# A change to a kernel

A Trainium2 kernel in raw Bass. Each change is traced through the code before it is run; then its result is given, and at the end why.

## The inputs

From the reference program:

~~~python
kernel_name = 'mk_adaln_d1_jaxref_r4_fb3e24'
~~~

The reference program's inputs, by name, type and shape:

~~~text
L0_attn_x: float32 [1, 2048, 512]
L0_attn_Wqkv_w: float32 [1536, 512]
L0_attn_Wqkv_b: float32 [1536]
L0_ffn_gate_w: float32 [32, 512]
L0_ffn_Wg: float32 [32, 512, 192]
L0_ffn_Wu: float32 [32, 512, 192]
L0_ffn_Wd: float32 [32, 192, 512]
L0_ffn_cWg: float32 [16, 512, 128]
L0_ffn_cWu: float32 [16, 512, 128]
L0_ffn_cWd: float32 [16, 128, 512]
L0_c: float32 [1, 512]
L0_wmod: float32 [512, 3072]
~~~

## The kernel

This version passes the check below. Parts that the changes do not touch are left out, as marked.

~~~python
from contextlib import ExitStack
import numpy as np
import concourse.bass as bass
from concourse import mybir
F32 = mybir.dt.float32
F32R = mybir.dt.float32r
F16 = mybir.dt.float16
I32 = mybir.dt.int32
U32 = mybir.dt.uint32
ALU = mybir.AluOpType
ACT = mybir.ActivationFunctionType
AX = mybir.AxisListType
P = 128
T, D = 2048, 512
H, DH = 16, 32
KT = D // P
TT = T // P
CH = 512
NCH = T // CH
EPS = 1e-5
WSLOTS = 4
SWAP = [(i + DH // 2) % DH for i in range(DH)]
def wait_apart(eng, sem, value, passed):
    value = eng.to_reg(value)
    eng.wait_ge(passed, 1)
    eng.wait_ge(sem, value)
def modulation_and_projection(nc, d, keep):
    with ExitStack() as ctx:
        sb = lambda name, shape, dt=F32: ctx.enter_context(nc.sbuf_tensor(name, shape, dt))
        sem = lambda name: ctx.enter_context(nc.semaphore(name))
        pb = lambda name: ctx.enter_context(nc.psum_tensor(name, [P, CH], F32))
        wmod = sb("wmod_sb", [P, WSLOTS, KT, D])
        c_col = sb("c_col", [P, KT])
        silu_c = sb("silu_c", [P, KT])
        silu_cb = sb("silu_cb", [P, KT, P])
        floor_t = sb("floor_t", [P, 2, D])
        w_qkv = sb("w_qkv", [P, KT, 3 * D])
        b_qk = sb("b_qk", [P, 8])
        b_v = sb("b_v", [P, D])
        cos_t = sb("cos_t", [P, T])
        sin_t = sb("sin_t", [P, T])
        x_n = sb("x_n", [P, 4, D])
        stats = sb("stats", [P, 4, 6])
        meanvar = sb("meanvar", [P, 4, 2])
        std = sb("std", [P, 4])
        rstd = sb("rstd", [P, 4])
        h_t = sb("h_t", [P, 2, KT, CH])
        biased = sb("biased", [P, 2, CH])
        swapped = sb("swapped", [P, 2, CH])
        by_cos = sb("by_cos", [P, 2, CH])
        rotated = sb("rotated", [P, 2, CH])
        part_hi = sb("part_hi", [P, 2, CH], F32R)
        part_lo = sb("part_lo", [P, 2, CH], F32R)
        eps_col = sb("eps_col", [P, 1])
        tp = [pb(f"tp{i}") for i in range(2)]
        pj = [pb(f"pj{i}") for i in range(4)]
        pm = [pb(f"pm{i}") for i in range(2)]
# ... lines 58 to 64 stand in the diff
        s_const = sem("constants_set")
        s_silu = sem("silu_done")
        s_sb = sem("silu_spread")
        s_mod = sem("mod_done")
        s_modc = sem("mod_copied")
        s_flo = sem("gate_floor")
        s_st = sem("stats_done")
        s_mv = sem("meanvar_done")
        s_std = sem("std_done")
        s_rs = sem("rstd_done")
        s_xn = sem("x_n_done")
        s_tp = sem("transposed")
        s_ht = sem("h_t_done")
        s_pj = sem("projected")
        s_bi = sem("biased_done")
        s_v = sem("v_done")
        s_sw = sem("swapped_done")
        s_sw2 = sem("sin_done")
        s_cos = sem("cos_done")
        s_rot = sem("rotated_done")
        s_hi = sem("hi_done")
        s_lo = sem("lo_done")
        s_store = [sem(f"parts{i}_stored") for i in range(2)]
        GROUPS = [0, 1, 3, 4, 2, 5]
        JOBS = 8
        block = ctx.enter_context(nc.Block())
        @block.sync
        def _(sp):
            sp.dma_start(c_col[:, :], d["c_col"]).then_inc(s_small, 16)
            sp.dma_start(b_qk[:, :], d["b_qk"]).then_inc(s_small, 16)
            sp.dma_start(b_v[:, :], d["b_v"].partition_broadcast(P)).then_inc(s_small, 16)
            wm = d["wmod"].rearrange("(k p) (g n) -> g p k n", p=P, n=D)
            xs = d["x"].rearrange("(c t p) n -> c p t n", p=P, t=4)
            sp.dma_start(x_all[:, 0:4], xs[0]).then_inc(s_x0, 16)
            for i, g in enumerate(GROUPS[:2]):
# ... lines 100 to 106 stand in the diff
            for c in range(1, NCH):
                sp.dma_start(x_all[:, 4 * c:4 * c + 4], xs[c]).then_inc(s_x, 16)
            for i, g in enumerate(GROUPS[2:], 2):
                if i >= WSLOTS:
                    sp.wait_ge(s_mod, i - WSLOTS + 1)
                sp.dma_start(wmod[:, i % WSLOTS], wm[g]).then_inc(s_wmod[g], 16)
            with sp.Fori(0, NCH) as c:
                for j in range(JOBS):
                    s, o = divmod(j, KT)
                    rows = slice(o * P, (o + 1) * P)
                    sp.wait_ge(s_hi, c * JOBS + j + 1)
                    sp.dma_start(d["qk_parts"][0, s, rows, bass.ds(c * CH, CH)], part_hi[:, j % 2].bitcast(F32)).then_inc(s_store[j % 2], 16)
                    sp.wait_ge(s_lo, c * JOBS + j + 1)
                    sp.dma_start(d["qk_parts"][1, s, rows, bass.ds(c * CH, CH)], part_lo[:, j % 2].bitcast(F32)).then_inc(s_store[j % 2], 16)
            for b in range(2):
                sp.wait_ge(s_store[b], NCH * JOBS * 16)
        @block.gpsimd
        def _(pool):
            nc.gpsimd.memset(ident[:, :], 0.0).then_inc(s_const, 1)
            pool.wait_ge(s_const, 1)
            nc.gpsimd.affine_select(out=ident[:, :], in_=ident[:, :], compare_op=ALU.not_equal, fill=1.0,
                                    base=0, pattern=[[-1, P]], channel_multiplier=1).then_inc(s_const, 1)
            nc.gpsimd.memset(v_all[:, :, :, DH:DH + 1], 1.0).then_inc(s_const, 1)
            nc.gpsimd.memset(eps_col[:, :], EPS).then_inc(s_const, 1)
            pool.wait_ge(s_silu, 1)
            nc.gpsimd.tensor_copy(silu_cb[:, :, :], silu_c[:, :].unsqueeze(2).to_broadcast([P, KT, P])).then_inc(s_sb, 1)
            pool.wait_ge(s_tab, 16 * 8)
            with pool.Fori(0, NCH) as c:
                for j in range(JOBS):
                    wait_apart(pool, s_bi, c * JOBS + j + 1, s_tab)
                    if j >= 2:
                        pool.wait_ge(s_rot, c * JOBS + j - 1)
                    nc.gpsimd.tensor_tensor(by_cos[:, j % 2], biased[:, j % 2], cos_t[:, bass.ds(c * CH, CH)],
                                            ALU.mult).then_inc(s_cos, 1)
                pool.wait_ge(s_rot, c * JOBS + JOBS)
        @block.scalar
        def _(act):
# ... lines 144 to 173 stand in the diff
                dve.wait_ge(s_mod, 5 + i)
                nc.vector.tensor_scalar(floor_t[:, 0], pm[i][:, :], -1.0, 0.25, ALU.mult, ALU.max).then_inc(s_flo, 1)
                nc.vector.tensor_scalar(floor_t[:, 1], pm[i][:, :], 0.25, None, ALU.max).then_inc(s_flo, 1)
                dve.wait_ge(s_flo, 6 * i + 2)
                nc.vector.tensor_tensor(floor_t[:, 1], floor_t[:, 1], floor_t[:, 0], ALU.max).then_inc(s_flo, 1)
                dve.wait_ge(s_flo, 6 * i + 3)
                nc.vector.tensor_scalar(floor_t[:, 0], pm[i][:, :], 0.0, 2.0, ALU.is_ge, ALU.mult).then_inc(s_flo, 1)
                dve.wait_ge(s_flo, 6 * i + 4)
                nc.vector.tensor_scalar(floor_t[:, 0], floor_t[:, 0], -1.0, None, ALU.add).then_inc(s_flo, 1)
# ... lines 183 to 190 stand in the diff
                for t in range(4):
                    wait_apart(dve, s_st, c * 4 + t + 1, s_x0)
                    last = nc.vector.bn_aggr(meanvar[:, t], stats[:, t])
                last.then_inc(s_mv, 1)
                dve.wait_ge(s_std, c + 1)
                nc.vector.reciprocal(rstd[:, :], std[:, :]).then_inc(s_rs, 1)
                dve.wait_ge(s_rs, c + 1)
                for t in range(4):
# ... lines 199 to 247 stand in the diff
                    for k in range(KT):
# ... lines 249 to 254 stand in the diff
                pe.wait_ge(s_wmod[g], 16)
                for k in range(KT):
# ... lines 257 to 288 stand in the diff
MASK = -56576.0
def block_pairs():
    return [(h, c, kt) for h in range(2) for c in range(NCH) for kt in range(0, 4 * c + 4, 2)]
def first_query(c, kt):
    return 0 if c == 0 and kt == 1 else max(0, (kt - 4 * c) * P)
def pv_until(k):
    return 40 * (k // NCH) + 2 * (k % NCH + 1) * (k % NCH + 2)
def max_units():
    return [(i, c, CH if c < i // 4 else (i % 4 + 1) * P) for i in range(TT) for c in range(i // 4 + 1)]
SLOTS = block_pairs()
UNITS = max_units()
LAST_OF_CHUNK = [n for n, (i, c, _) in enumerate(UNITS) if i % 4 == 3 and c == i // 4]
N_S = len(SLOTS)
N_BLK = 2 * N_S
KEEP_P = 8
PV_LAG = 2
FOLD_LAG = 4
UNIT_FROM, UNIT_TO = 5, N_S - 3
def max_items():
    out = []
    for n in range(len(UNITS)):
        out.append(("unit", n))
        out += [("rows", cq) for cq, last in enumerate(LAST_OF_CHUNK) if n == last + 3]
    return out + [("rows", NCH - 1)]
ITEMS = max_items()
N_I = len(ITEMS)
ROWS_ITEM = [ITEMS.index(("rows", cq)) for cq in range(NCH)]
def items_of(slot):
    last = [N_I - 1] if slot == N_S - 1 else []
    span = UNIT_TO - UNIT_FROM + 1
    return [y for y in range(N_I - 1) if UNIT_FROM + y * span // (N_I - 1) == slot] + last
def ended_chunk(slot):
    h, c, kt = SLOTS[slot]
    return NCH * h + c if kt == 4 * c + 2 else None
def attention(nc, d, keep):
    with ExitStack() as ctx:
        sb = lambda name, shape, dt=F32: ctx.enter_context(nc.sbuf_tensor(name, shape, dt))
        sem = lambda name: ctx.enter_context(nc.semaphore(name))
        pb = lambda name, shape: ctx.enter_context(nc.psum_tensor(name, shape, F32))
        ident, v_all, x_all, gate_row = (keep[n] for n in ("ident", "v_all", "x_all", "gate_row"))
        rows = QK_ROWS + 2
        q_st = [[sb(f"q_st{b}{h}", [rows, T], F32R) for h in range(2)] for b in range(2)]
        k_st = [[sb(f"k_st{b}{h}", [rows, T], F32R) for h in range(2)] for b in range(2)]
        v_h = [sb(f"v_h{h}", [P, TT, DH + 1]) for h in range(2)]
        probs = sb("probs", [P, KEEP_P, CH])
        o_t = sb("o_t", [P, 2, CH])
        ident16 = sb("ident16", [P, P], F16)
        mask16 = sb("mask16", [P, P], F16)
        fold = sb("fold", [P, DH + 1])
        max_part = sb("max_part", [P, 2, TT, NCH])
        max_q = sb("max_q", [P, 2, 4])
        neg_hi = sb("neg_hi", [P, 2, 4], F32R)
# ... lines 341 to 343 left out
        out_h = sb("out_h", [P, 4, DH])
        s_bank = pb("s_bank", [P, 2, CH])
        m_bank = pb("m_bank", [P, 2, 2, CH])
        o_bank = pb("o_bank", [P, 2, CH])
        s_cst = sem("constants_set2")
        s_zero = sem("o_bank_zeroed")
        s_ld = [[sem(f"stack{b}{h}_loaded") for h in range(2)] for b in range(2)]
# ... lines 351 to 356 left out
        s_mrow = [sem(f"neg_rows{c}_placed") for c in range(NCH)]
# ... lines 358 to 368 left out
        MASKED = [n for n, (h, c, kt) in enumerate(SLOTS) if kt >= 4 * c]
        @block.sync
        def _(sp):
            parts = d["qk_parts"]
            def load(pair, b, h):
                order = [(0, 0), (0, 1), (1, 0)] if h == 0 else [(0, 1), (0, 0), (1, 0)]
                for r, (qp, kp) in enumerate(order):
                    src = bass.ds((pair * 2 + h) * DH, DH)
                    sp.dma_start(q_st[b][h][r * DH:(r + 1) * DH, :].bitcast(F32), parts[qp, 0, src, :]).then_inc(s_ld[b][h], 16)
                    sp.dma_start(k_st[b][h][r * DH:(r + 1) * DH, :].bitcast(F32), parts[kp, 1, src, :]).then_inc(s_ld[b][h], 16)
            def place_max(pair, b, cq):
                sp.wait_ge(s_red, pair * N_I + ROWS_ITEM[cq] + 1)
                for h in range(2):
                    for part in range(2):
                        r = h * 8 + part * 4
                        sp.dma_start(q_st[b][h][QK_ROWS + part:QK_ROWS + part + 1, cq * CH:(cq + 1) * CH].bitcast(F32),
# ... lines 385 to 400 left out
            for cq in range(NCH):
                place_max(0, 0, cq)
            with sp.Fori(0, PAIRS // 2 - 1) as it:
# ... lines 404 to 406 left out
            for c in range(NCH):
                sp.wait_ge(s_mrow[c], PAIRS * 64)
        @block.gpsimd
        def _(pool):
            def copy_v(head, h):
                nc.gpsimd.tensor_copy(v_h[h][:, :, :], v_all[:, :, bass.ds(head, 1), :].rearrange("p t o w -> p t (o w)")
# ... lines 413 to 421 left out
            nc.gpsimd.affine_select(out=fold[:, :], in_=fold[:, :], compare_op=ALU.not_equal, fill=1.0,
                                    base=0, pattern=[[-1, DH + 1]], channel_multiplier=1).then_inc(s_cst, 1)
            pool.wait_ge(s_cst, 6)
            nc.gpsimd.affine_select(out=fold[:, :], in_=fold[:, :], compare_op=ALU.not_equal, fill=1.0,
                                    base=-P // 2, pattern=[[-1, DH + 1]], channel_multiplier=1).then_inc(s_cst, 1)
# ... lines 427 to 429 left out
            def step(st, first, last):
                for n in MASKED:
# ... lines 432 to 440 left out
                    if c == 0 and kt == 2:
                        if h == 0 and not first:
# ... lines 443 to 448 left out
            with pool.Fori(0, PAIRS // 2 - 1) as it:
# ... lines 450 to 453 left out
        def _(act):
            def copy_o(st, k, first):
                act.wait_ge(s_pv, st * N_BLK + pv_until(k))
                if not (first and k < 2):
                    act.wait_ge(s_comb, 8 * st + k - 1)
                nc.scalar.activation(o_t[:, k % 2], o_bank[:, k % 2], ACT.Copy).then_inc(s_oe, 1)
            def step(st, first, last):
                for n in range(N_S):
                    h, c, kt = SLOTS[n]
                    for j in range(2):
                        blk = 2 * n + j
                        act.wait_ge(s_s, st * N_BLK + blk + 1)
                        if not (first and blk < KEEP_P):
                            act.wait_ge(s_pv, st * N_BLK + blk - KEEP_P + 1)
                        q0 = first_query(c, kt + j)
                        nc.scalar.activation(probs[:, blk % KEEP_P, q0:], s_bank[:, blk % 2, q0:], ACT.Exp,
                                             scale=DH ** -0.5).then_inc(s_exp, 1)
                    if n >= PV_LAG and ended_chunk(n - PV_LAG) is not None:
                        copy_o(st, ended_chunk(n - PV_LAG), first)
                    if n == PV_LAG - 1 and not first:
                        copy_o(st - 1, 2 * NCH - 1, False)
                if last:
                    copy_o(st, 2 * NCH - 1, first)
            act.wait_ge(s_zero, 1)
            step(0, True, False)
            with act.Fori(0, PAIRS // 2 - 1) as it:
# ... lines 480 to 483 left out
        def _(dve):
# ... lines 485 to 488 left out
            def max_of_chunk(pair, cq):
                m = pair * NCH + cq
# ... lines 491 to 494 left out
                nc.vector.tensor_scalar(neg_hi[:, :, :], max_q[:, :, :], -1.0, None, ALU.mult).then_inc(s_nh, 1)
                dve.wait_ge(s_nh, m + 1)
                nc.vector.tensor_copy(neg_cols[:, :, 0], neg_hi[:, :, :]).then_inc(s_nc, 1)
                nc.vector.scalar_tensor_tensor(neg_cols[:, :, 1], max_q[:, :, :], -1.0, neg_hi[:, :, :], ALU.mult,
                                               ALU.subtract).then_inc(s_nc, 1)
            def copy_rows(pair, y, cq, first):
# ... lines 501 to 503 left out
                elif not first:
                    dve.wait_ge(s_mrow[cq + 2], pair * 64)
                nc.vector.tensor_copy(neg_rows[:, cq % 2], m_bank[0:16, y % 2, 0, 0:P]).then_inc(s_red, 1)
            def item(pair, y, first):
                what, arg = ITEMS[y]
                if what == "rows":
                    copy_rows(pair, y, arg, first)
# ... lines 511 to 514 left out
            def normalize(st, k, head):
                h, c = divmod(k, 4)
                dve.wait_ge(s_comb, 8 * st + k + 1)
                o = o_bank[:, k % 2, 0:4 * (DH + 1)].rearrange("p (i w) -> p i w", i=4)
                nc.vector.reciprocal(rden[:, :], o[:, :, DH]).then_inc(s_rd, 1)
                dve.wait_ge(s_rd, 8 * st + k + 1)
                nc.vector.tensor_tensor(out_h[:, :, :], o[:, :, 0:DH], rden[:, :].unsqueeze(2).to_broadcast([P, 4, DH]),
                                        ALU.mult).then_inc(s_norm, 1)
                dve.wait_ge(s_norm, 8 * st + k + 1)
                cols = bass.ds(head * DH, DH)
                nc.vector.tensor_tensor(out_h[:, :, :], out_h[:, :, :], gate_row[:, 0:1, cols].to_broadcast([P, 4, DH]),
                                        ALU.mult).then_inc(s_og, 1)
                dve.wait_ge(s_og, 8 * st + k + 1)
                nc.vector.tensor_tensor(x_all[:, 4 * c:4 * c + 4, cols], x_all[:, 4 * c:4 * c + 4, cols], out_h[:, :, :],
                                        ALU.add).then_inc(s_x2, 1)
# ... lines 530 to 536 left out
            def step(st, first, last):
                for what, arg in timeline(first, last):
                    if what == "item":
                        item(st + 1, arg, False)
                    elif what == "fold":
                        normalize(st, arg, 2 * st + arg // NCH)
                    elif what == "fold before":
                        normalize(st - 1, arg, 2 * st - 2 + arg // NCH)
            step(0, True, False)
            with dve.Fori(0, PAIRS // 2 - 1) as it:
# ... lines 547 to 550 left out
        def _(pe):
            def unit(pair, b, y, u):
# ... lines 553 to 555 left out
                for h in range(2):
                    r = slice(h * DH, (h + 1) * DH)
                    last = nc.tensor.matmul(m_bank[:, y % 2, h, 0:w], q_st[b][h][r, i * P:(i + 1) * P],
                                            k_st[b][h][r, c * CH:c * CH + w], start=True, stop=True)
# ... lines 560 to 564 left out
            def item(pair, b, y, first):
                if not (first and y < 2):
# ... lines 567 to 570 left out
                else:
                    pe.wait_ge(s_nc, 2 * (pair * NCH + arg) + 2)
                    nc.tensor.transpose(m_bank[0:16, y % 2, 0, 0:P], neg_cols[:, :, :, :].rearrange("p h s i -> p (h s i)"),
                                        ident[:, :]).then_inc(s_max, 1)
            def scores(st, s, n, first):
                h, c, kt = SLOTS[n]
                for j in range(2):
                    blk = 2 * n + j
                    if not (first and blk < 2):
                        pe.wait_ge(s_exp, st * N_BLK + blk - 1)
                    q0 = first_query(c, kt + j)
                    nc.tensor.matmul(s_bank[:, blk % 2, q0:], k_st[s][h][:, (kt + j) * P:(kt + j + 1) * P],
                                     q_st[s][h][:, c * CH + q0:(c + 1) * CH], start=True, stop=True).then_inc(s_s, 1)
            def pv(st, n, first):
                h, c, kt = SLOTS[n]
                k = NCH * h + c
# ... lines 587 to 591 left out
                if kt == 0:
                    if c == 0:
                        pe.wait_ge(s_vh, 2 * st + h + 1)
                    if not (first and k < 2):
                        pe.wait_ge(s_norm, 8 * st + k - 1)
                for j in range(2):
                    q0 = first_query(c, kt + j)
                    last = nc.tensor.matmul(o_bank[64 * j:64 * j + DH + 1, k % 2, q0:], v_h[h][:, kt + j, :],
                                            probs[:, (2 * n + j) % KEEP_P, q0:], start=(kt == 0), stop=(kt == 4 * c + 2))
                    last.then_inc(s_pv, 1)
            def fold_o(st, k):
                pe.wait_ge(s_oe, 8 * st + k + 1)
                for i in range(4):
                    last = nc.tensor.matmul(o_bank[:, k % 2, i * (DH + 1):(i + 1) * (DH + 1)], o_t[:, k % 2, i * P:(i + 1) * P],
# ... lines 606 to 613 left out
            def step(st, s, first, last, loaded):
                for what, arg in timeline(first, last):
                    if what == "scores":
# ... lines 617 to 619 left out
                        scores(st, s, arg, first)
                    elif what == "pv":
                        pv(st, arg, first)
                    elif what == "pv before":
                        pv(st - 1, arg, False)
                    elif what == "item":
# ... lines 626 to 629 left out
                    elif what == "fold":
                        fold_o(st, arg)
                    elif what == "fold before":
                        fold_o(st - 1, arg)
            step(0, 0, True, False, 1)
            with pe.Fori(0, PAIRS // 2 - 1) as it:
# ... lines 636 to 638 left out
def timeline(first, last):
    out = []
    for n in range(N_S + FOLD_LAG if last else N_S):
# ... lines 642 to 645 left out
        if n < FOLD_LAG:
            k = ended_chunk(n - FOLD_LAG)
            if not first and k is not None:
                out.append(("fold before", k))
        elif ended_chunk(n - FOLD_LAG) is not None:
            out.append(("fold", ended_chunk(n - FOLD_LAG)))
        if n < PV_LAG:
            if not first:
                out.append(("pv before", N_S + n - PV_LAG))
        elif n - PV_LAG < N_S:
# ... lines 656 to 668 left out
def route(nc, d, keep):
    with ExitStack() as ctx:
        sb = lambda name, shape, dt=F32: ctx.enter_context(nc.sbuf_tensor(name, shape, dt))
        sem = lambda name: ctx.enter_context(nc.semaphore(name))
        pb = lambda name, shape: ctx.enter_context(nc.psum_tensor(name, shape, F32))
        ident, mod_col, x_all, weights, tile_list, n_pairs = (
            keep[n] for n in ("ident", "mod_col", "x_all", "weights", "tile_list", "n_pairs"))
        gate_w = sb("gate_w", [P, KT, E_N])
        stats = sb("stats2", [P, 4, 6])
        meanvar = sb("meanvar2", [P, 4, 2])
        std = sb("std2", [P, 4])
        rstd = sb("rstd2", [P, 4])
        eps_col = sb("eps_col2", [P, 1])
        x_n = sb("x_n2", [P, 2, 4, D])
        h_t = sb("h_t2", [P, 2, KT, CH])
# ... lines 684 to 699 left out
        before = sb("before", [P, P], F16)
# ... lines 701 to 703 left out
        slot_i = sb("slot_i", [P, NCH, TOP, 4], I32)
        row_no = sb("row_no", [P, TOP, TT], I32)
        blank = sb("blank", [P, 5 * P], I32)
        zero_rows = sb("zero_rows", [P // 4, D])
# ... lines 708 to 718 left out
        tp = [pb(f"tp2_{i}", [P, CH]) for i in range(2)]
# ... lines 720 to 728 left out
        s_mv = sem("meanvar_done2")
        s_std = sem("std_done2")
        s_rs = sem("rstd_done2")
        s_xn = sem("x_n_done2")
        s_xns = [sem(f"x_n_stored{i}") for i in range(2)]
        s_tp = sem("transposed2")
        s_ht = sem("h_t_done2")
# ... lines 736 to 750 left out
        def _(sp):
# ... lines 752 to 758 left out
            for c in range(NCH):
                b = c % 2
                sp.wait_ge(s_xn, c * 4 + 4)
                sp.dma_start(d["x_norm"][c * CH:(c + 1) * CH, :].rearrange("(t p) n -> p t n", p=P),
                             x_n[:, b]).then_inc(s_xns[b], 16)
# ... lines 764 to 770 left out
            for b in range(2):
                sp.wait_ge(s_xns[b], 16 * NCH // 2)
        @block.gpsimd
        def _(pool):
# ... lines 775 to 777 left out
            nc.gpsimd.memset(eps_col[:, :], EPS).then_inc(s_cst, 1)
# ... lines 779 to 794 left out
            for c in range(NCH):
                b = c % 2
                pool.wait_ge(s_slot, c + 1)
                for t in range(4):
                    for k in range(TOP):
                        nc.gpsimd.indirect_dma_start(
                            out=d["slots"], out_offset=bass.IndirectOffsetOnAxis(ap=slot_i[:, c, k, t:t + 1], axis=0),
# ... lines 802 to 804 left out
        def _(act):
            def modulate(c, b):
                act.wait_ge(s_mv, c + 1)
                nc.scalar.activation(std[:, :], meanvar[:, :, 1], ACT.Sqrt, bias=eps_col[:, :]).then_inc(s_std, 1)
                for k in range(KT):
                    act.wait_ge(s_tp, c * KT + k + 1)
                    nc.scalar.activation(h_t[:, b, k], tp[k % 2][:, :], ACT.Identity, bias=mod_col[:, 2, k:k + 1],
                                         scale=mod_col[:, 3, k:k + 1]).then_inc(s_ht, 1)
            modulate(0, 0)
            for c in range(NCH):
                if c + 1 < NCH:
                    modulate(c + 1, (c + 1) % 2)
# ... lines 817 to 819 left out
        def _(dve):
            spread_e = lambda ap: ap.unsqueeze(1).to_broadcast([P, 4, E_N])
            def normalize(c, b):
# ... lines 823 to 825 left out
                for t in range(4):
                    dve.wait_ge(s_st, c * 4 + t + 1)
                    last = nc.vector.bn_aggr(meanvar[:, t], stats[:, t])
                last.then_inc(s_mv, 1)
                dve.wait_ge(s_std, c + 1)
                nc.vector.reciprocal(rstd[:, :], std[:, :]).then_inc(s_rs, 1)
                dve.wait_ge(s_rs, c + 1)
                for t in range(4):
                    nc.vector.tensor_scalar(x_n[:, b, t], x_all[:, c * 4 + t],
                                            meanvar[:, t, 0:1], rstd[:, t:t + 1],
                                            ALU.subtract, ALU.mult).then_inc(s_xn, 1)
            def choose(c, b):
# ... lines 838 to 852 left out
                with nc.allow_low_precision("ones and zeros"):
                    link(nc.vector.tensor_reduce(mask_h[:, :, :], onehot[:, :, :, :].rearrange("p k t e -> p t e k"),
                                                 AX.X, ALU.add))
                for t in range(3):
                    link(nc.vector.tensor_tensor(count_h[:, t + 1], count_h[:, t], mask_h[:, t], ALU.add))
                nc.vector.tensor_tensor(count_h[:, 4], count_h[:, 3], mask_h[:, 3], ALU.add).then_inc(s_mask, 1)
                dve.wait_ge(s_mask, c + 1)
                link(nc.vector.tensor_reduce(row_max[:, :], logits[:, :, :], AX.X, ALU.max))
                for k in range(TOP):
                    link(nc.vector.tensor_tensor(picked[:, k], onehot[:, k], logits[:, :, :], ALU.mult))
                link(nc.vector.tensor_reduce(top_logit[:, :, :], picked[:, :, :, :], AX.X, ALU.add))
                nc.vector.tensor_tensor(top_logit[:, :, :], top_logit[:, :, :],
                                        row_max[:, :].unsqueeze(1).to_broadcast([P, TOP, 4]), ALU.subtract
# ... lines 866 to 868 left out
                link(nc.vector.tensor_tensor(slot_f[:, :, :], pos[b][:, :, :], spread_e(region_of[:, :]), ALU.add))
                for k in range(TOP):
                    link(nc.vector.tensor_tensor(picked[:, k], onehot[:, k], slot_f[:, :, :], ALU.mult))
                link(nc.vector.tensor_reduce(slot_k[:, :, :], picked[:, :, :, :], AX.X, ALU.add))
# ... lines 873 to 875 left out
                link(nc.vector.tensor_reduce(top_sum[:, :], top_exp[:, :, :].rearrange("p k t -> p t k"), AX.X, ALU.add))
# ... lines 877 to 914 left out
            nc.vector.tensor_scalar(n_pairs[:, 0:1], flag_sum[:, N_MORE * CHUNKS - 1:], float(CHUNKS), None,
                                    ALU.add).then_inc(s_list, 1)
            dve.wait_ge(s_list, 2)
        @block.tensor
        def _(pe):
            pe.wait_ge(s_gw, 16)
            pe.wait_ge(s_cst2, 8)
            def route_logits(c, b):
                pe.wait_ge(s_xn, c * 4 + 4)
                for k in range(KT):
                    if k >= 2:
                        pe.wait_ge(s_ht, c * KT + k - 1)
# ... lines 927 to 929 left out
                    last.then_inc(s_tp, 1)
                pe.wait_ge(s_ht, (c + 1) * KT)
# ... lines 932 to 944 left out
            pe.wait_ge(s_d, 2 * NCH)
# ... lines 946 to 950 left out
def experts(nc, d, keep):
    with ExitStack() as ctx:
        sb = lambda name, shape, dt=F32: ctx.enter_context(nc.sbuf_tensor(name, shape, dt))
        sem = lambda name: ctx.enter_context(nc.semaphore(name))
        pb = lambda name, shape: ctx.enter_context(nc.psum_tensor(name, shape, F32))
        ident, mod_col, tile_list, n_pairs = (keep[n] for n in ("ident", "mod_col", "tile_list", "n_pairs"))
# ... lines 957 to 977 left out
        tp = [pb("tp3", [P, CH]), gu[0]]
        s_rg = [sem(f"gather_rows{b}_loaded") for b in range(2)]
        s_ri = [sem(f"scatter_rows{b}_loaded") for b in range(2)]
        s_wgu = [sem(f"w_gu{b}_loaded") for b in range(2)]
        s_wd = [sem(f"w_d{b}_loaded") for b in range(2)]
# ... lines 983 to 989 left out
        s_tp = sem("x_transposed")
# ... lines 991 to 993 left out
        s_silu = sem("silu_done2")
# ... lines 995 to 1004 left out
        def _(sp):
# ... lines 1006 to 1017 left out
            def load_weights(pair, b):
                e = pair[0] * 2 + b
                sp.dma_start(w_gu[b][:, :, :], d["w_gu"][bass.ds(e, 1)].rearrange("o (k p) n -> p (o k) n", p=P)).then_inc(s_wgu[b], 16)
                sp.dma_start(w_d[b][:, 0, :], d["w_d"][bass.ds(e, 1), 0:P].rearrange("o p n -> p (o n)")).then_inc(s_wd[b], 16)
                for half in range(2):
                    sp.dma_start(w_d[b][half * REST:(half + 1) * REST, 1, :],
                                 d["w_d"][bass.ds(e, 1), P:I_BIG].rearrange("o p n -> p (o n)")).then_inc(s_wd[b], 16)
            def load_chunk(pair):
                c = pair[0]
                sp.dma_start(c_gu[:, :, :], d["w_gu_s"][bass.ds(c, 1)].rearrange("o (k p) n -> p (o k) n", p=P)).then_inc(s_c, 16)
                sp.dma_start(c_d[:, :], d["w_d_s"][bass.ds(c, 1)].rearrange("o p n -> p (o n)")).then_inc(s_c, 16)
# ... lines 1029 to 1063 left out
        def _(pool):
            def gather(g, b):
                wait_apart(pool, s_tok, g + 1, one)
                for j, (s0, n) in enumerate(SUBS):
                    nc.gpsimd.indirect_dma_start(
                        out=x_g[b][0:n, j, :], out_offset=None, in_=d["x_norm"],
                        in_offset=bass.IndirectOffsetOnAxis(ap=toks_i[b][0:n, j:j + 1], axis=0)).then_inc(s_xg[b], 16)
# ... lines 1071 to 1083 left out
        def _(act):
            def weights_high(pair, b):
                act.wait_ge(s_wgu[b], pair * 16 + 16)
                nc.scalar.activation(w_gu_p[b][:, 0], w_gu[b][:, :, :], ACT.Copy).then_inc(s_wgh, 1)
                act.wait_ge(s_wd[b], pair * 48 + 48)
                nc.scalar.activation(w_d_p[b][:, 0], w_d[b][:, :, :], ACT.Copy).then_inc(s_wdh, 1)
            def chunk_gu_high(it):
                act.wait_ge(s_c, it * 32 + 32)
                nc.scalar.activation(c_gu_p[:, 0], c_gu[:, :, :], ACT.Copy).then_inc(s_cgh, 1)
            def modulate(g, k):
                act.wait_ge(s_tp, g * KT + k + 1)
                nc.scalar.activation(x_t[:, k], tp[k % 2][:, 0:SLOT_TILE], ACT.Identity, bias=mod_col[:, 2, k:k + 1],
                                     scale=mod_col[:, 3, k:k + 1]).then_inc(s_xt[0], 1)
            def x_high(g):
                for odd in range(2):
                    act.wait_ge(s_xt[odd], g * 2 + 2)
                nc.scalar.activation(x_p[:, 0], x_t[:, :, :], ACT.Copy).then_inc(s_xh, 1)
            def gate(g, j):
                act.wait_ge(s_gu, g * 5 + (1, 3, 4)[j])
                rows = slice(0, REST) if j == 1 else slice(0, P)
                nc.scalar.activation(gated[rows, j], gu[(0, 2, 3)[j]][rows, 0:SLOT_TILE], ACT.Silu).then_inc(s_silu, 1)
            def act_high(g, j):
                rows = slice(0, REST) if j == 1 else slice(0, P)
                act.wait_ge(s_act, g * 3 + j + 1)
                nc.scalar.activation(a_p[rows, j, 0], act_t[rows, j], ACT.Copy).then_inc(s_ah, 1)
# ... lines 1109 to 1114 left out
            with act.Fori(0, n) as it:
                for b in range(2):
                    g = it * 2 + b
                    weights_high(it + b, 1 - b)
                    if b == 0:
                        act.wait_ge(s_c, it * 32 + 32)
                        nc.scalar.activation(c_d_p[:, 0], c_d[:, :], ACT.Copy).then_inc(s_cdh, 1)
# ... lines 1122 to 1132 left out
                    for i, (s0, m) in enumerate(SUBS):
                        act.wait_ge(s_y, g * 3 + i + 1)
                        nc.scalar.activation(y_sb[b][0:m, i, :], yb[i % 2][0:m, :], ACT.Copy).then_inc(s_yc, 1)
# ... lines 1136 to 1138 left out
        def _(dve):
            def low(part, whole, high, done):
                nc.vector.tensor_tensor(part, whole, high, ALU.subtract).then_inc(done, 1)
# ... lines 1142 to 1149 left out
            def modulate(g, k):
                dve.wait_ge(s_tp, g * KT + k + 1)
                nc.vector.tensor_scalar(x_t[:, k], tp[k % 2][:, 0:SLOT_TILE], mod_col[:, 3, k:k + 1], mod_col[:, 2, k:k + 1],
                                        ALU.mult, ALU.add).then_inc(s_xt[1], 1)
# ... lines 1154 to 1170 left out
            with dve.Fori(0, n) as it:
                for b in range(2):
                    g = it * 2 + b
                    weights_low(g + 1, 1 - b)
                    for j in range(3):
                        rows = slice(0, REST) if j == 1 else slice(0, P)
                        dve.wait_ge(s_silu, g * 3 + j + 1)
                        dve.wait_ge(s_gu, g * 5 + (2, 3, 5)[j])
                        if j == 2:
                            nc.vector.scalar_tensor_tensor(act_t[:, 2], gated[:, 2], SMALL_SCALE, gu[4][:, 0:SLOT_TILE],
                                                           ALU.mult, ALU.mult).then_inc(s_act, 1)
                        else:
                            up = gu[1][:, 0:SLOT_TILE] if j == 0 else gu[2][REST:P, 0:SLOT_TILE]
                            nc.vector.tensor_tensor(act_t[rows, j], gated[rows, j], up, ALU.mult).then_inc(s_act, 1)
# ... lines 1185 to 1201 left out
        def _(pe):
            def transpose_x(g, b, k):
# ... lines 1204 to 1207 left out
                last.then_inc(s_tp, 1)
# ... lines 1209 to 1255 left out
def combine(nc, d, keep):
    with ExitStack() as ctx:
        sb = lambda name, shape, dt=F32: ctx.enter_context(nc.sbuf_tensor(name, shape, dt))
        sem = lambda name: ctx.enter_context(nc.semaphore(name))
# ... lines 1260 to 1264 left out
        s_in = [sem(f"y_in{b}_loaded") for b in range(BUFS)]
# ... lines 1266 to 1279 left out
        def _(act):
            for t in range(TT):
# ... lines 1282 to 1284 left out
                nc.scalar.activation(acc[t % 2][:, :], y_in[t % BUFS][:, 0, :], ACT.Copy,
                                     scale=weights[:, 0, t:t + 1]).then_inc(s_w0, 1)
# ... lines 1287 to 1294 left out
        def _(dve):
            def finish(t):
# ... lines 1297 to 1299 left out
                nc.vector.tensor_tensor(res[t % 2][:, :], acc[t % 2][:, :], x_all[:, t], ALU.add).then_inc(s_res, 1)
            for t in range(TT):
                dve.wait_ge(s_w0, t + 1)
                dve.wait_ge(s_in[t % BUFS], 16 * (t // BUFS) + 16)
                for k in range(1, TOP):
                    if k > 1:
                        dve.wait_ge(s_acc, 3 * t + k - 1)
                    nc.vector.scalar_tensor_tensor(acc[t % 2][:, :], y_in[t % BUFS][:, k], weights[:, k, t:t + 1],
                                                   acc[t % 2][:, :], ALU.mult, ALU.add).then_inc(s_acc, 1)
# ... lines 1309 to 1312 left out
        def _(pool):
            for t in range(TT):
                pool.wait_ge(s_acc, 3 * t + 3)
                nc.gpsimd.tensor_tensor(acc[t % 2][:, :], acc[t % 2][:, :], gate_row[:, 1], ALU.mult).then_inc(s_gate, 1)
def adaln_moe_kernel(nc, d):
# ... lines 1318 to 1324 left out
    with ExitStack() as ctx:
        sb = lambda name, shape, dt=F32: ctx.enter_context(nc.sbuf_tensor(name, shape, dt))
        keep = {
            "ident": sb("ident", [P, P]),
            "mod_col": sb("mod_col", [P, 4, KT]),
# ... lines 1330 to 1335 left out
        with nc.sbuf_tensor("v_all", [P, TT, H, DH + 1], F32) as v_all:
# ... lines 1337 to 1347 left out
def kernel(**inputs):
# ... lines 1349 to 1352 left out
    bias = a["L0_attn_Wqkv_b"]
# ... lines 1354 to 1376 left out
~~~

## The check

Each version is built for the chip and then run in the instruction-level simulator with its race detector on. The run must end, and the outputs must be finite and agree with the reference within bounds. A version can fail by a data race, a semaphore race, a deadlock, NaN or inf, wrong values, a read of memory that it has not written, or a refusal by the build. The simulator fills memory that was never written with NaN and refuses most reads of bytes that still belong to an earlier tile.

## Change 1, to the kernel above

~~~diff
--- before.py
+++ after.py
@@ -58,7 +58,7 @@
         ident, mod_col, gate_row, v_all, x_all = (keep[n] for n in ("ident", "mod_col", "gate_row", "v_all", "x_all"))
         s_small = sem("small_loaded")
         s_wmod = [sem(f"wmod{g}_loaded") for g in range(6)]
-        s_w = sem("w_loaded")
+        s_w = [sem(f"w_{n}_loaded") for n in ("q", "k", "v")]
         s_tab = sem("tables_loaded")
         s_x0 = sem("x_first_loaded")
         s_x = sem("x_rest_loaded")
@@ -100,7 +100,7 @@
                 sp.dma_start(wmod[:, i], wm[g]).then_inc(s_wmod[g], 16)
             w_view = d["w_t"].rearrange("(k p) n -> p k n", p=P)
             for n in range(3):
-                sp.dma_start(w_qkv[:, :, n * D:(n + 1) * D], w_view[:, :, n * D:(n + 1) * D]).then_inc(s_w, 16)
+                sp.dma_start(w_qkv[:, :, n * D:(n + 1) * D], w_view[:, :, n * D:(n + 1) * D]).then_inc(s_w[n], 16)
             for r in range(4):
                 sp.dma_start(cos_t[DH * r:DH * r + DH, :], d["cos"]).then_inc(s_tab, 16)
                 sp.dma_start(sin_t[DH * r:DH * r + DH, :], d["sin"]).then_inc(s_tab, 16)
@@ -144,30 +144,37 @@
             act.wait_ge(s_small, 48)
             nc.scalar.activation(silu_c[:, :], c_col[:, :], ACT.Silu).then_inc(s_silu, 1)
             act.wait_ge(s_const, 4)
-            with act.Fori(0, NCH // 2) as pair:
-                for b in range(2):
-                    c = pair * 2 + b
-                    act.wait_ge(s_mv, c + 1)
-                    nc.scalar.activation(std[:, :], meanvar[:, :, 1], ACT.Sqrt, bias=eps_col[:, :]).then_inc(s_std, 1)
-                    for k in range(KT):
-                        act.wait_ge(s_tp, c * KT + k + 1)
-                        if k == 0:
-                            act.wait_ge(s_modc, 2)
-                        nc.scalar.activation(h_t[:, b, k], tp[k % 2][:, :], ACT.Identity, bias=mod_col[:, 0, k:k + 1],
-                                             scale=mod_col[:, 1, k:k + 1]).then_inc(s_ht, 1)
-                    for j in range(JOBS):
-                        act.wait_ge(s_pj, c * 12 + j + 1)
-                        if j >= 2:
-                            act.wait_ge(s_cos, c * JOBS + j - 1)
-                            act.wait_ge(s_sw, c * JOBS + j - 1)
-                        nc.scalar.activation(biased[:, j % 2], pj[j % 4][:, :], ACT.Identity,
-                                             bias=b_qk[:, j:j + 1]).then_inc(s_bi, 1)
-                        act.wait_ge(s_rot, c * JOBS + j + 1)
-                        if j >= 2:
-                            act.wait_ge(s_store[j % 2], (c * (JOBS // 2) + j // 2) * 32)
-                        nc.scalar.activation(part_hi[:, j % 2], rotated[:, j % 2], ACT.Copy).then_inc(s_hi, 1)
-                    for p in range(2):
-                        act.wait_ge(s_store[p], (c + 1) * (JOBS * 16))
+            def modulate(c, b):
+                act.wait_ge(s_mv, c + 1)
+                nc.scalar.activation(std[:, :], meanvar[:, :, 1], ACT.Sqrt, bias=eps_col[:, :]).then_inc(s_std, 1)
+                for k in range(KT):
+                    act.wait_ge(s_tp, c * KT + k + 1)
+                    if k == 0:
+                        act.wait_ge(s_modc, 2)
+                    nc.scalar.activation(h_t[:, b, k], tp[k % 2][:, :], ACT.Identity, bias=mod_col[:, 0, k:k + 1],
+                                         scale=mod_col[:, 1, k:k + 1]).then_inc(s_ht, 1)
+            def chunk(c, b, last):
+                for j in range(JOBS):
+                    act.wait_ge(s_pj, c * 12 + j + 1)
+                    if j >= 2:
+                        act.wait_ge(s_cos, c * JOBS + j - 1)
+                        act.wait_ge(s_sw, c * JOBS + j - 1)
+                    nc.scalar.activation(biased[:, j % 2], pj[j % 4][:, :], ACT.Identity,
+                                         bias=b_qk[:, j:j + 1]).then_inc(s_bi, 1)
+                    act.wait_ge(s_rot, c * JOBS + j + 1)
+                    if j >= 2:
+                        act.wait_ge(s_store[j % 2], (c * (JOBS // 2) + j // 2) * 32)
+                    nc.scalar.activation(part_hi[:, j % 2], rotated[:, j % 2], ACT.Copy).then_inc(s_hi, 1)
+                if not last:
+                    modulate(c + 1, 1 - b)
+                for p in range(2):
+                    act.wait_ge(s_store[p], (c + 1) * (JOBS * 16))
+            modulate(0, 0)
+            with act.Fori(0, NCH // 2 - 1) as pair:
+                chunk(pair * 2, 0, False)
+                chunk(pair * 2 + 1, 1, False)
+            chunk(NCH - 2, 0, False)
+            chunk(NCH - 1, 1, True)
         @block.vector
         def _(dve):
             def gate(i, g):
@@ -183,8 +190,8 @@
                 dve.wait_ge(s_flo, 6 * i + 5)
                 nc.vector.tensor_tensor(gate_row[:, i], floor_t[:, 0], floor_t[:, 1], ALU.mult).then_inc(s_flo, 1)
                 dve.wait_ge(s_flo, 6 * i + 6)
-            def ln(c, b):
-                if b == 1:
+            def ln(c, first):
+                if not first:
                     dve.wait_ge(s_x, (NCH - 1) * 16)
                 for t in range(4):
                     nc.vector.bn_stats(stats[:, t], x_all[:, bass.ds(c * 4 + t, 1)].rearrange("p o n -> p (o n)")).then_inc(s_st, 1)
@@ -199,49 +206,56 @@
                     last = nc.vector.tensor_scalar(x_n[:, t], x_all[:, bass.ds(c * 4 + t, 1)].rearrange("p o n -> p (o n)"), meanvar[:, t, 0:1], rstd[:, t:t + 1],
                                                    ALU.subtract, ALU.mult)
                     last.then_inc(s_xn, 1)
-            for i, g in enumerate(GROUPS[:4]):
+            def mod_part(i):
                 dve.wait_ge(s_mod, i + 1)
                 nc.vector.tensor_scalar(mod_col[:, i], pm[i % 2][:, 0:KT], 1.0 if i % 2 else 0.0, None,
                                         ALU.add).then_inc(s_modc, 1)
+            def chunk(c, last):
+                for j in range(JOBS):
+                    n = c * JOBS + j
+                    wait_apart(dve, s_bi, n + 1, s_x0)
+                    if j >= 2:
+                        dve.wait_ge(s_rot, n - 1)
+                    nc.vector.stream_shuffle(swapped[:, j % 2], biased[:, j % 2], SWAP).then_inc(s_sw, 1)
+                    dve.wait_ge(s_sw, n + 1)
+                    nc.vector.tensor_tensor(swapped[:, j % 2], swapped[:, j % 2], sin_t[:, bass.ds(c * CH, CH)],
+                                            ALU.mult).then_inc(s_sw2, 1)
+                    dve.wait_ge(s_sw2, n + 1)
+                    dve.wait_ge(s_cos, n + 1)
+                    if j >= 2:
+                        dve.wait_ge(s_lo, n - 1)
+                        dve.wait_ge(s_hi, n - 1)
+                    nc.vector.tensor_tensor(rotated[:, j % 2], by_cos[:, j % 2], swapped[:, j % 2],
+                                            ALU.add).then_inc(s_rot, 1)
+                    dve.wait_ge(s_hi, n + 1)
+                    if j >= 2:
+                        dve.wait_ge(s_store[j % 2], (c * (JOBS // 2) + j // 2) * 32)
+                    nc.vector.tensor_tensor(part_lo[:, j % 2], rotated[:, j % 2], part_hi[:, j % 2],
+                                            ALU.subtract).then_inc(s_lo, 1)
+                if not last:
+                    ln(c + 1, False)
+                for t in range(4):
+                    dve.wait_ge(s_pj, c * 12 + JOBS + t + 1)
+                    nc.vector.tensor_tensor(v_all[:, bass.ds(c * 4 + t, 1), :, 0:DH].rearrange("p o h w -> p (o h) w"),
+                                            pj[t % 4][:, :].rearrange("p (h w) -> p h w", w=DH),
+                                            b_v[:, :].rearrange("p (h w) -> p h w", w=DH), ALU.add).then_inc(s_v, 1)
             dve.wait_ge(s_x0, 16)
-            with dve.Fori(0, NCH // 2) as pair:
-                for b in range(2):
-                    c = pair * 2 + b
-                    ln(c, b)
-                    for j in range(JOBS):
-                        n = c * JOBS + j
-                        wait_apart(dve, s_bi, n + 1, s_x0)
-                        if j >= 2:
-                            dve.wait_ge(s_rot, n - 1)
-                        nc.vector.stream_shuffle(swapped[:, j % 2], biased[:, j % 2], SWAP).then_inc(s_sw, 1)
-                        dve.wait_ge(s_sw, n + 1)
-                        nc.vector.tensor_tensor(swapped[:, j % 2], swapped[:, j % 2], sin_t[:, bass.ds(c * CH, CH)],
-                                                ALU.mult).then_inc(s_sw2, 1)
-                        dve.wait_ge(s_sw2, n + 1)
-                        dve.wait_ge(s_cos, n + 1)
-                        if j >= 2:
-                            dve.wait_ge(s_lo, n - 1)
-                            dve.wait_ge(s_hi, n - 1)
-                        nc.vector.tensor_tensor(rotated[:, j % 2], by_cos[:, j % 2], swapped[:, j % 2],
-                                                ALU.add).then_inc(s_rot, 1)
-                        dve.wait_ge(s_hi, n + 1)
-                        if j >= 2:
-                            dve.wait_ge(s_store[j % 2], (c * (JOBS // 2) + j // 2) * 32)
-                        nc.vector.tensor_tensor(part_lo[:, j % 2], rotated[:, j % 2], part_hi[:, j % 2],
-                                                ALU.subtract).then_inc(s_lo, 1)
-                    for t in range(4):
-                        dve.wait_ge(s_pj, c * 12 + JOBS + t + 1)
-                        nc.vector.tensor_tensor(v_all[:, bass.ds(c * 4 + t, 1), :, 0:DH].rearrange("p o h w -> p (o h) w"),
-                                                pj[t % 4][:, :].rearrange("p (h w) -> p h w", w=DH),
-                                                b_v[:, :].rearrange("p (h w) -> p h w", w=DH), ALU.add).then_inc(s_v, 1)
+            ln(0, True)
+            mod_part(0)
+            mod_part(1)
+            with dve.Fori(0, NCH // 2 - 1) as pair:
+                chunk(pair * 2, False)
+                chunk(pair * 2 + 1, False)
+            chunk(NCH - 2, False)
+            chunk(NCH - 1, True)
+            mod_part(2)
+            mod_part(3)
             gate(0, 2)
             gate(1, 5)
         @block.tensor
         def _(pe):
-            pe.wait_ge(s_silu, 1)
-            pe.wait_ge(s_const, 4)
-            for i, g in enumerate(GROUPS[:4]):
-                pe.wait_ge(s_wmod[g], 16)
+            def mod_part(i):
+                pe.wait_ge(s_wmod[GROUPS[i]], 16)
                 if i >= 2:
                     pe.wait_ge(s_modc, i - 1)
                 for m in range(KT):
@@ -249,6 +263,48 @@
                         last = nc.tensor.matmul(pm[i % 2][:, m:m + 1], wmod[:, i % WSLOTS, k, m * P:(m + 1) * P],
                                                 silu_c[:, k:k + 1], start=(k == 0), stop=(k == KT - 1))
                 last.then_inc(s_mod, 1)
+            def transposes(c):
+                pe.wait_ge(s_xn, c * 4 + 4)
+                for k in range(KT):
+                    if k >= 2:
+                        pe.wait_ge(s_ht, c * KT + k - 1)
+                    for t in range(4):
+                        last = nc.tensor.transpose(tp[k % 2][:, t * P:(t + 1) * P], x_n[:, t, k * P:(k + 1) * P],
+                                                   ident[:, :])
+                    last.then_inc(s_tp, 1)
+            def chunk(c, b, first, last):
+                for j in range(JOBS + 4):
+                    if j % 4 == 0:
+                        pe.wait_ge(s_w[j // 4], 16)
+                    if j >= 4:
+                        pe.wait_ge(s_bi, c * JOBS + j - 3)
+                    elif not first:
+                        pe.wait_ge(s_v, c * 4 - 3 + j)
+                    for k in range(KT):
+                        if j == 0:
+                            pe.wait_ge(s_ht, c * KT + k + 1)
+                        if j < JOBS:
+                            last_mm = nc.tensor.matmul(pj[j % 4][:, :], w_qkv[:, k, j * P:(j + 1) * P], h_t[:, b, k],
+                                                       start=(k == 0), stop=(k == KT - 1))
+                        else:
+                            t = j - JOBS
+                            last_mm = nc.tensor.matmul(pj[j % 4][:, :], h_t[:, b, k, t * P:(t + 1) * P],
+                                                       w_qkv[:, k, 2 * D:3 * D], start=(k == 0), stop=(k == KT - 1))
+                    last_mm.then_inc(s_pj, 1)
+                if not last:
+                    transposes(c + 1)
+            pe.wait_ge(s_silu, 1)
+            pe.wait_ge(s_const, 4)
+            mod_part(0)
+            mod_part(1)
+            transposes(0)
+            chunk(0, 0, True, False)
+            with pe.Fori(0, NCH // 2 - 1) as pair:
+                chunk(pair * 2 + 1, 1, False, False)
+                chunk(pair * 2 + 2, 0, False, False)
+            chunk(NCH - 1, 1, False, True)
+            mod_part(2)
+            mod_part(3)
             pe.wait_ge(s_sb, 1)
             pe.wait_ge(s_modc, 4)
             for i, g in enumerate(GROUPS[4:]):
@@ -257,32 +313,6 @@
                     last = nc.tensor.matmul(pm[i][:, :], silu_cb[:, k], wmod[:, (i + 4) % WSLOTS, k], start=(k == 0),
                                             stop=(k == KT - 1))
                 last.then_inc(s_mod, 1)
-            pe.wait_ge(s_w, 48)
-            with pe.Fori(0, NCH // 2) as pair:
-                for b in range(2):
-                    c = pair * 2 + b
-                    for k in range(KT):
-                        pe.wait_ge(s_xn, c * 4 + 4)
-                        if k >= 2:
-                            pe.wait_ge(s_ht, c * KT + k - 1)
-                        for t in range(4):
-                            last = nc.tensor.transpose(tp[k % 2][:, t * P:(t + 1) * P], x_n[:, t, k * P:(k + 1) * P],
-                                                       ident[:, :])
-                        last.then_inc(s_tp, 1)
-                    pe.wait_ge(s_ht, (c + 1) * KT)
-                    for j in range(JOBS + 4):
-                        if j >= 4:
-                            pe.wait_ge(s_bi, c * JOBS + j - 3)
-                        for k in range(KT):
-                            if j < JOBS:
-                                last = nc.tensor.matmul(pj[j % 4][:, :], w_qkv[:, k, j * P:(j + 1) * P], h_t[:, b, k],
-                                                        start=(k == 0), stop=(k == KT - 1))
-                            else:
-                                t = j - JOBS
-                                last = nc.tensor.matmul(pj[j % 4][:, :], h_t[:, b, k, t * P:(t + 1) * P],
-                                                        w_qkv[:, k, 2 * D:3 * D], start=(k == 0), stop=(k == KT - 1))
-                        last.then_inc(s_pj, 1)
-                    pe.wait_ge(s_v, (c + 1) * 4)
 PAIRS = H // 2
 BLK = 2 * NCH
 QK_ROWS = 3 * DH
~~~

### Trace

1. Hunks in order.
   - `s_w` becomes three semaphores, one per q, k, v column block of `w_qkv`; SP increments `s_w[n]` by 16.
   - ACT: the loop splits into `modulate(c, b)` and `chunk(c, b, last)`, with modulate of chunk c+1 issued before the `s_store` waits of chunk c. Touches `h_t`, `tp`, `std`, `biased`, `part_hi`.
   - DVE: `ln(c, first)`, `mod_part(i)` and `chunk(c, last)`; `ln(c + 1)` moves before the v adds of chunk c; mod parts 2 and 3 move to the end.
   - PE: `mod_part`, `transposes`, `chunk`; the full `s_v` wait becomes one per bank; `s_ht` is waited per k; mod parts 2 and 3 move after the last chunk, and the old loop goes.

2. `s_w`. The wait `pe.wait_ge(s_w[j // 4], 16)` stands at j = 0, 4, 8. Columns `j * P` for j 0..3 are 0..511 (block 0), j 4..7 are 512..1023 (block 1), and j 8..11 read `2 * D:3 * D` (block 2). Each semaphore has one DMA, so 16 means all 16 parts landed, as the Trainium skill's page "DMA: Bandwidth & Descriptors" requires. Two more semaphores join a few dozen in this phase, against the 256 on the core, of which some are reserved. Closed.

3. Trip counts, NCH = 4. ACT: `modulate(0, 0)`; `Fori(0, 1)` gives chunks 0 and 1; then 2 (b 0) and 3 (b 1, last). Modulate runs for 1, 2, 3 with b 1, 0, 1. DVE: ln 0, chunks 0, 1, 2, 3 with ln 1, 2, 3. PE: transposes 0, chunk 0, loop chunks 1 (b 1) and 2 (b 0), chunk 3; transposes 1, 2, 3 inside. Buffers agree: chunk c reads `h_t[c % 2]` everywhere.

4. Does the start deadlock? PE `mod_part(0)` and `mod_part(1)` wait only on `s_wmod[0]` and `s_wmod[1]`, which SP issues first. DVE runs `ln(0)`, which needs `s_std` 1 from ACT; ACT gives it on `s_mv` 1. `s_xn` reaches 4, PE transposes k = 0, 1, then waits `s_ht` >= 1. ACT at k = 0 waits `s_tp` 1 and `s_modc` 2; DVE reaches both mod parts after `ln(0)`, and `s_mod` 2 is already given. SP's later waits for `s_mod` 1 and 2 are met there too, before its store loop. No cycle.

5. Does the steady state deadlock? In chunk c, PE at j = 11 needs `s_bi` = 8c+8, so ACT's eight jobs, which need cos, sw and rot from Pool and DVE, and the store counts. None of these needs anything after PE's j = 7. Then DVE's `ln(c + 1)` needs ACT's Sqrt; ACT's `modulate(c + 1)` needs `s_tp`; PE's `transposes(c + 1)` follows j = 11 without needing the v adds. DVE then does the v adds, needing `s_pj` 12c+9..12c+12, already reached. PE chunk c+1 j = 0 waits `s_v` 4c+1. ACT's store waits come after its modulate, and SP depends only on hi and lo. Everything advances.

6. `pj` banks. Chunk 1, j = 0: `c * 4 - 3 + j` = 1, the add of t = 0 that read `pj[0]`; j = 3: 4, `pj[3]`. Chunk 3: 9..12. j = 4 waits `s_bi` 8c+1, the read of `pj[0]`; j = 8 waits 8c+5, the read by job 4; j = 11 waits 8c+8. Chunk 0 needs no wait on fresh banks. Every overwrite has its reader's count.

7. `tp` banks. Could `transposes(c + 1)` at k = 0, 1 overwrite tiles ACT still reads? PE at j = 0 of chunk c, k = 3, waited `s_ht` 4c+4, so all four reads finished. At k = 2, 3 the waits are 4(c+1)+1 and +2, the reads of the same bank two earlier. Closed by those lines.

8. `h_t`. `modulate(2, 0)` writes `h_t[0]`, last read by PE's v matmuls of chunk 0. ACT waits `s_tp` 9, from a transpose issued after chunks 0 and 1; the Trainium skill's page "TensorE: Matmul & The Clock Gate" states that matmuls complete in program order. PE's own reads are gated per k at j = 0, and the later j reuse those four. Ordered.

9. `x_n`, single buffer. `ln(c + 1)` overwrites it after DVE waited `s_bi` 8c+8, which follows `s_pj` of chunk c, hence the transposes of c. `meanvar` and `std`: DVE waited `s_std` of c; ACT's next Sqrt waits `s_mv` c+2, after the reciprocal of c (its `s_rs` was waited). x rows: `if not first` waits `s_x` 48, all three DMAs, and `ln(0)` has `s_x0` 16. Clean.

10. Stores. `part_hi` j = 0 of the next chunk has no own wait; ACT's closing waits `(c + 1) * (JOBS * 16)` = 128(c+1) still precede it. Per chunk each parity gets 4 × 32 = 128, so this matches. DVE's `part_lo` j = 0, 1 follow `s_hi` of the new chunk, behind those waits. `biased` slots 0, 1 are free since ACT waited `s_rot` 8c+8, after cos and sw.

11. Mod parts 2, 3 and gates. PE mod part 2 waits `s_modc` 1 before writing `pm[0]`, mod part 3 waits 2 for `pm[1]`; `s_mod` becomes 3, 4; DVE adds to `mod_col[:, 2]` and `[:, 3]`, `s_modc` 4, which PE awaits before the gate matmuls into `pm`. Slots 2 and 3 of `wmod` hold groups 3 and 4; groups 2 and 5 went to slots 0 and 1 after `s_mod` 1 and 2. Gate counts 5 and 6 hold. ACT reads only columns 0 and 1 here, disjoint from the late writes.

12. The removed `pe.wait_ge(s_v, (c + 1) * 4)`: for the last chunk no engine waits `s_v` 13..16. Is `v_all` unfinished when attention starts? DVE then runs mod parts and gates, and waits on `s_flo` 12 from a later DVE instruction; the Vector queue is strict FIFO, and the code elsewhere lets one `last.then_inc` stand for four ops. The wait on later work covers the adds.

13. Static c now reaches `to_reg` and `bass.ds` as integers. `bass.ds` with integers already occurs in `normalize` through `step(0, True, False)`. For `to_reg` with an integer no printed line decides; a small doubt remains about it and about the register count.

14. Weighing: no missing count was found. The riskiest access is the overwrite of `pj[0..3]` beside the delayed v adds, closed by `pe.wait_ge(s_v, c * 4 - 3 + j)`. The forecast is a pass, the remaining doubt being the builder and the end of phase.

Verdict before the run: it passes the check (chance of passing: 85 in 100).

### Result

The version failed with a data race.

~~~text
RaceCondition: Single-core race (core 0)
READ(sin_t) without proper synchronization with prior op WRITE(sin_t) that updates tables_loaded to 32, but this READ only waited on tables_loaded >= 0. The prior op is SDMA packets on HWDGE queue of SP (qSPDynamicHW) engines 0,1,2,3,4,5,6,7,8,9,10,11,12,13,14,15 (#10 on engine 0).
Prior Instruction I-62 :  SP DMACopy out=[dt.float32@sin_t_set:[[2048, 32], [1, 2048]]] in=[dt.float32@in_sin_set:[[2048, 32], [1, 2048]]] queue=qSPDynamicHW mode=Copy oob_is_err=True cce_op=AluOpType.bypass single_packet=False ant_dge_precooked=True  update:S[tables_loaded]+=16
Current Instruction I-588 : DVE TensorTensor wait:S[swapped_done]>=1 out=[dt.float32@swapped_set:[[1024, 128], [1, 512]]] in=[dt.float32@swapped_set:[[1024, 128], [1, 512]], dt.float32@sin_t_set:[[2048, 128], [1, 512]]] op=AluOpType.mult  update:S[sin_done]++1
~~~

## Trying a fix

The message says that DVE's `tensor_tensor` multiplying `swapped` by `sin_t` (I-588) is not ordered after the SP DMA I-62, which takes `s_tab` to 32; DVE's knowledge of that semaphore is 0. DVE has no wait on `s_tab`. Before the change it waited for `s_mod` 4 first, so PE had passed `s_wmod` of groups 3 and 4, whose DMAs SP issues after the eight table DMAs; their increments land behind the table writes on each engine. The change puts `mod_part(2)` and `mod_part(3)` after the last chunk, so chunk 0 loses that cover. Pool's own wait protects `cos_t`, but DVE multiplies before waiting for `s_cos`. A repair by a wait on `s_tab` must supply all 128 counts before DVE's first chunk. One wait before the loop serves every chunk and keeps the new order.

~~~diff
--- before.py
+++ after.py
@@ -244,4 +244,5 @@
             mod_part(0)
             mod_part(1)
+            dve.wait_ge(s_tab, 16 * 8)
             with dve.Fori(0, NCH // 2 - 1) as pair:
                 chunk(pair * 2, False)
~~~

Eight DMAs of 16 give `s_tab` exactly 128, so the wait covers every partition of `sin_t`, as Pool's wait does for `cos_t`. SP issues the tables without waiting for any engine, so the new wait cannot close a cycle. The other data that the chunks read have waits of their own or a chain through ACT or PE. What remains is a second fault hidden behind this one, at the delayed `s_v` adds or in the left-out lines; a pass is likely. Chance of passing: 86 in 100.

The patched version passed the check.

The run confirms that the race on `sin_t` is gone and that no fault behind it showed; the patched version was not run on a chip. The patch cures the fault and keeps the whole change. Because 128 counts the `cos` loads too, DVE's first shuffle and first `sin_t` multiply also wait for those. The code shows another place for the wait: directly before that multiply, which leaves the shuffle free. So the 128 counts are needed before the first `sin_t` multiply, and not before the whole first chunk as the try says.

## Why change 1 failed

The rule is the completion semaphore: the Trainium skill's page "DMA: Bandwidth & Descriptors" makes it the ordering that a reader of loaded data has, so the first reader needs a wait that implies the load.

The kernel before the change had no DVE wait on `s_tab` either. The later `wmod` loads covered it: by the same page each engine's increment lands after that engine's earlier writes. The message names engines 0 to 15 for the `sin_t` load. That all 16 serve the later `wmod` loads too, and that the checker credits this chain, is likely.

A chip is exposed too. Whether stale bytes would be read in practice is not run.

The trace in hindsight. The forecast of the trace was wrong. No step visited `swapped[:, j % 2], sin_t[:, bass.ds(c * CH, CH)]`; the trace never asked who writes `sin_t` before its first read.

Step 11 handled the moved `mod_part(2)` and `mod_part(3)` but checked only `pm`, `mod_col`, `wmod` and the gate counts. It did not ask what else `pe.wait_ge(s_wmod[GROUPS[i]], 16)` guarded. Step 14 named the `pj` banks as the riskiest access and left its doubt to the builder and the end of phase; the missing wait was on `s_tab`.

Listing SP's issue order would have shown it: the three `s_small` loads, `x_all[:, 0:4]`, groups 0 and 1, the three `w_qkv` blocks, then the tables, then the rest. Every load awaited on the chain to job 0's `sin_t` multiply in the new order stands before the tables; Pool's `s_tab` wait is not on that chain. Step 5 named cos as a need of the jobs, but in job 0 the `s_cos` wait stands after the `sin_t` multiply.

Step 12 rests the last v adds on a strict FIFO queue and a wait on a later instruction; the message does not touch that, and the patched version keeps it. The counts in steps 3, 6, 7 and 10 hold on recount.

To carry over. When a wait on a later DMA load is moved later or removed, list the loads issued earlier on that queue whose completion it implied, and find for the first reader of them on each engine a remaining wait, direct or through a chain, that implies the load.
